# A change to a kernel

A Trainium2 kernel in raw Bass for eight cores. Each change is traced through the code before it is run; then its result is given, and at the end why.

## The inputs

From the reference program:

~~~python
kernel_name = 'mk_macaron_d1_jaxref_r8_66164c'
_drawn_inputs = setup_inputs
def setup_inputs(seed: int=0):
    np.random.seed(seed)
    _w = jnp.asarray
    def _L0_attn_setup():
        import jax, jax.numpy as jnp
        import numpy as np
        B, S, E, H, D = (1, 256, 128, 16, 64)
        LAM_INIT = 0.8
        LN_EPS = 1e-05
        key = jax.random.key(seed)
        ks = jax.random.split(key, 6)
        w = 0.02
        return {'X': jax.random.normal(ks[0], (B, S, E), dtype=jnp.float32), 'Wq': jax.random.normal(ks[1], (H, E, 2 * D), dtype=jnp.float32) * w, 'bq': jnp.zeros((H, 2 * D), dtype=jnp.float32), 'Wk': jax.random.normal(ks[2], (H, E, 2 * D), dtype=jnp.float32) * w, 'bk': jnp.zeros((H, 2 * D), dtype=jnp.float32), 'Wv': jax.random.normal(ks[3], (H, E, D), dtype=jnp.float32) * w, 'bv': jnp.zeros((H, D), dtype=jnp.float32), 'Wo': jax.random.normal(ks[4], (H * D, E), dtype=jnp.float32) * w, 'bo': jnp.zeros((E,), dtype=jnp.float32), 'gamma': jnp.ones((E,), dtype=jnp.float32), 'beta': jnp.zeros((E,), dtype=jnp.float32), 'lam': jnp.float32(0.5)}
    _L0_attn_in = _L0_attn_setup()
    def _L0_ffn_setup():
        import jax, jax.numpy as jnp
        import numpy as np
        NUM_EXPERTS = 8
        HIDDEN = 128
        FFN = 512
        BATCH = 2
        SEQ = 256
        key = jax.random.key(seed)
        k_x, k_g, k_u, k_d = jax.random.split(key, 4)
        scale_in = 1.0 / np.sqrt(HIDDEN)
        scale_mid = 1.0 / np.sqrt(FFN)
        return {'hidden_states': jax.random.normal(k_x, (BATCH, SEQ, HIDDEN), dtype=jnp.float32), 'Wg': jax.random.normal(k_g, (NUM_EXPERTS, HIDDEN, FFN), dtype=jnp.float32) * scale_in, 'Wu': jax.random.normal(k_u, (NUM_EXPERTS, HIDDEN, FFN), dtype=jnp.float32) * scale_in, 'Wd': jax.random.normal(k_d, (NUM_EXPERTS, FFN, HIDDEN), dtype=jnp.float32) * scale_mid}
    _L0_ffn_in = _L0_ffn_setup()
    _d = {'L0_attn_X': _L0_attn_in['X'], 'L0_attn_Wq': _L0_attn_in['Wq'], 'L0_attn_bq': _L0_attn_in['bq'], 'L0_attn_Wk': _L0_attn_in['Wk'], 'L0_attn_bk': _L0_attn_in['bk'], 'L0_attn_Wv': _L0_attn_in['Wv'], 'L0_attn_bv': _L0_attn_in['bv'], 'L0_attn_Wo': _L0_attn_in['Wo'], 'L0_attn_bo': _L0_attn_in['bo'], 'L0_attn_gamma': _L0_attn_in['gamma'], 'L0_attn_beta': _L0_attn_in['beta'], 'L0_attn_lam': _L0_attn_in['lam'], 'L0_ffn_Wg': _L0_ffn_in['Wg'], 'L0_ffn_Wu': _L0_ffn_in['Wu'], 'L0_ffn_Wd': _L0_ffn_in['Wd']}
    _x0 = _d['L0_attn_X']
    _d['L0_attn_X'] = jax.random.normal(jax.random.fold_in(jax.random.key(seed), 1), (8, 512, 128), dtype=_x0.dtype)
    del _x0
    return _d
def setup_inputs(seed=0):
    import zlib
    import numpy as np
    out = dict(_drawn_inputs(seed))
    spreads = {'L0_attn_bq': (0.0, 0.8),
     'L0_attn_bk': (0.0, 2.0),
     'L0_attn_bv': (0.0, 0.672),
     'L0_attn_bo': (0.0, 0.27),
     'L0_attn_gamma': (1.0, 0.577),
     'L0_attn_beta': (0.0, 0.605)}
    factors = {'L0_attn_Wq': 8.0, 'L0_attn_Wk': 8.0, 'L0_attn_Wv': 7.524}
    for name, (base, spread) in spreads.items():
        noise = np.random.default_rng([zlib.crc32(name.encode()), seed]).standard_normal(out[name].shape)
        drawn = base * np.exp(spread * noise) if base else spread * noise
        out[name] = jnp.asarray(drawn.astype(out[name].dtype))
    for name, factor in factors.items():
        out[name] = (out[name] * factor).astype(out[name].dtype)
    return out
~~~

## The kernel

This version passes the check below. Parts that the changes do not touch are left out, as marked.

~~~python
from contextlib import ExitStack
import concourse.bass as bass
from concourse import mybir
F32 = mybir.dt.float32
F32R = mybir.dt.float32r
ALU = mybir.AluOpType
ACT = mybir.ActivationFunctionType
AX_X = mybir.AxisListType.X
P = 128
CORES = 8
LN_EPS = 1e-5
FFN_SCALE = 0.5
ATTN_SCALE = 1.0 - 0.8
DMA = 16
def f32(ap):
    return ap.bitcast(F32)
def three_pass(nc, out, w_hi, w_lo, m_hi, m_lo, start, stop, low_ready=None, same_group=False):
    nc.tensor.matmul(out, w_hi, m_hi, start=start, stop=False, skip_group_check=same_group)
    nc.tensor.matmul(out, w_lo, m_hi, start=False, stop=False, skip_group_check=same_group)
    if low_ready is not None:
        nc.tensor.wait_ge(*low_ready)
    return nc.tensor.matmul(out, w_hi, m_lo, start=False, stop=stop, skip_group_check=same_group)
def wait(engine, semaphore, count):
    if count > 0:
        engine.wait_ge(semaphore, count)
class Memory:
    def __init__(self, nc, ctx):
        self.nc, self.ctx = nc, ctx
    def sb(self, name, shape, dt=F32):
        return self.ctx.enter_context(self.nc.sbuf_tensor(name, shape, dt))
    def ps(self, name, shape):
        return self.ctx.enter_context(self.nc.psum_tensor(name, shape, F32))
    def sem(self, name):
        return self.ctx.enter_context(self.nc.semaphore(name))
def macaron(nc, X, Wq, bq, Wk, bk, Wv, bv, Wo, bo, gamma, beta, lam, Wg, Wu, Wd, out):
    with ExitStack() as ctx:
        program(nc, Memory(nc, ctx), ctx, X, Wq, bq, Wk, bk, Wv, bv, Wo, bo, gamma, beta, lam, Wg, Wu, Wd, out)
def program(nc, m, ctx, X, Wq, bq, Wk, bk, Wv, bv, Wo, bo, gamma, beta, lam, Wg, Wu, Wd, out):
    NE, E, F = Wg.shape
    S = X.shape[1]
    J = S // P
    H, _, D2 = Wq.shape
    D = Wv.shape[2]
    FC = F // P
    NC = NE * FC
    PASSES = 2
    PAIRS = H // 2
    QT = J
    SLOTS = H * QT
    SCORE_SCALE = D ** -0.5
    assert D2 == 2 * D == P and E == P and FC == 4 and SCORE_SCALE == 0.125 and H % 4 == 0
    RING = 2
    NH = 5
    KB, HB = 3, 4
    E1, E2 = 5, 4
    HALF_SLOTS = 4
    HALVES = 2
    HALF = J // HALVES
    HS = HALF * P
    ident = m.sb("ident", [P, P])
    x_a, x_b = m.sb("x_a", [P, J, E]), m.sb("x_b", [P, J, E])
    z, z_hi, z_lo = m.sb("z", [P, J, E]), m.sb("z_hi", [P, S], F32R), m.sb("z_lo", [P, S], F32R)
    bn, mv, rstd = m.sb("bn", [P, J, 6]), m.sb("mv", [P, J, 2]), m.sb("rstd", [P, J])
    var_eps, minus_half = m.sb("var_eps", [P, J]), m.sb("minus_half", [P, J])
    turn_T, y = m.sb("turn_T", [P, S]), m.sb("y", [P, J, E])
    act_warm = m.sb("act_warm", [P, 1])
    raw = [m.sb(f"raw_{n}", [P, RING, F]) for n in "gud"]
    w_hi = [m.sb(f"w{n}_hi", [P, RING, F], F32R) for n in "gud"]
    w_lo = [m.sb(f"w{n}_lo", [P, RING, F], F32R) for n in "gud"]
    wqk_hi, wqk_lo = m.sb("wqk_hi", [P, H, 2 * P], F32R), m.sb("wqk_lo", [P, H, 2 * P], F32R)
    wv_hi, wv_lo = m.sb("wv_hi", [P, H, D], F32R), m.sb("wv_lo", [P, H, D], F32R)
    wo_hi, wo_lo = m.sb("wo_hi", [P, PAIRS, E], F32R), m.sb("wo_lo", [P, PAIRS, E], F32R)
    bq_s, bk_s, bo_s = m.sb("bq_s", [P, H]), m.sb("bk_s", [P, H]), m.sb("bo_s", [P, 1])
    bv_s = m.sb("bv_s", [P, PAIRS])
    BIAS_ROWS = 2 * H + PAIRS + 1
    bias_rows = m.sb("bias_rows", [BIAS_ROWS, P])
    z8_hi, z8_lo = m.sb("z8_hi", [P, S], F32R), m.sb("z8_lo", [P, S], F32R)
    raw_lam, minus_lam, one_minus_lam = m.sb("raw_lam", [P, 1]), m.sb("minus_lam", [P, 1]), m.sb("one_minus_lam", [P, 1])
    gamma_b, beta_b = m.sb("gamma_b", [P, 1, E]), m.sb("beta_b", [P, 1, E])
    q_hi, q_lo = m.sb("q_hi", [P, KB, S], F32R), m.sb("q_lo", [P, KB, S], F32R)
    k_hi, k_lo = m.sb("k_hi", [P, KB, S], F32R), m.sb("k_lo", [P, KB, S], F32R)
    v_sb = m.sb("v_sb", [P, J, H, D])
    neg_max, sums, recips = m.sb("neg_max", [P, E1, 2]), m.sb("sums", [P, E1, 2]), m.sb("recips", [P, E1, 2])
    e1, e2 = m.sb("e1", [P, E1, S]), m.sb("e2", [P, E2, S])
    room = m.sb("room", [P, HB * J * S])
    probs_kq = room[:].rearrange("p (n k q) -> p n k q", n=HB, k=J)
    QK, V, O = H * 2 * P, H * D, PAIRS * E
    raw_qk = room[:, 0:QK].rearrange("p (h c) -> p h c", h=H)
    raw_v = room[:, QK:QK + V].rearrange("p (h d) -> p h d", h=H)
    raw_o = room[:, QK + V:QK + V + O].rearrange("p (g e) -> p g e", e=E)
    o_hi, o_lo = m.sb("o_hi", [P, S], F32R), m.sb("o_lo", [P, S], F32R)
    gate, hid = e1[:, 0:2], e1[:, 2:4]
    held = [t[:, n] for t in (k_hi, k_lo, q_hi, q_lo) for n in range(KB)]
    h_hi, h_lo = held[0:NH], held[NH:2 * NH]
    psA = [m.ps(f"psA{i}", [P, 2, S]) for i in range(2)]
    psT, psO, psY, psM = m.ps("psT", [P, J, P]), m.ps("psO", [P, S]), m.ps("psY", [P, S]), m.ps("psM", [P, S])
    psG, psU = [psA[0][:, n] for n in range(2)], [psA[1][:, n] for n in range(2)]
    psD = psY
    psH = [psM[:, 0:HS], psO[:, 0:HS]]
    tiles = [slice(half * HALF, (half + 1) * HALF) for half in range(HALVES)]
    cols = [slice(half * HS, (half + 1) * HS) for half in range(HALVES)]
    ident_done, out_done = m.sem("ident_done"), m.sem("out_done")
    x_in = [m.sem(f"x_in{half}") for half in range(HALVES)]
    loaded = [m.sem(f"loaded{s}") for s in range(RING)]
    first_in = [m.sem(f"first_in{k}") for k in range(3)]
    w_first_pool = m.sem("w_first_pool")
    w_hi_done, w_first, w_split, w_hi_dve = m.sem("w_hi_done"), m.sem("w_first"), m.sem("w_split"), m.sem("w_hi_dve")
    in_bias, in_rows, rows_turned, z8_done = m.sem("in_bias"), m.sem("in_rows"), m.sem("rows_turned"), m.sem("z8_done")
    a_hi_done, a_lo_done, bias_done = m.sem("a_hi_done"), m.sem("a_lo_done"), m.sem("bias_done")
    stats_done, mean_done, var_done, rstd_done = m.sem("stats_done"), m.sem("mean_done"), m.sem("var_done"), m.sem("rstd_done")
    z_done, zT_done, z_hi_done, z_lo_done = m.sem("z_done"), m.sem("zT_done"), m.sem("z_hi_done"), m.sem("z_lo_done")
    g_done, u_done, d_done = m.sem("g_done"), m.sem("u_done"), m.sem("d_done")
    gate_done, hid_done, h_hi_done, h_lo_done = m.sem("gate_done"), m.sem("hid_done"), m.sem("h_hi_done"), m.sem("h_lo_done")
    dT_copied, dT_back, x_done = m.sem("dT_copied"), m.sem("dT_back"), m.sem("x_done")
    m_filled, m_hi, m_read = m.sem("m_filled"), m.sem("m_hi"), m.sem("m_read")
    v_read_act, v_read_dve = m.sem("v_read_act"), m.sem("v_read_dve")
    scores, max_done, exp_done, recip_done = m.sem("scores"), m.sem("max_done"), m.sem("exp_done"), m.sem("recip_done")
    e1_scaled, e2_dve, e2_pool, probs_dve, probs_pool = (
        m.sem(n) for n in ("e1_scaled", "e2_dve", "e2_pool", "probs_dve", "probs_pool"))
    probs_T, copied_act, copied_dve = m.sem("probs_T"), m.sem("copied_act"), m.sem("copied_dve")
    pv_done, o_hi_done, o_lo_done, wo_done = m.sem("pv_done"), m.sem("o_hi_done"), m.sem("o_lo_done"), m.sem("wo_done")
    y_T_done, y_turned, y_scaled, residual_done, x2_done = (
        m.sem(n) for n in ("y_T_done", "y_turned", "y_scaled", "residual_done", "x2_done"))
    NORMS = [("z", 0, 0), ("z", 0, 1), ("z", 1, 0), ("z", 1, 1), ("y", 0, 0), ("y", 0, 1), ("z", 2, 0), ("z", 2, 1)]
    X_v, out_v = X[0].rearrange("(p j) e -> p j e", j=J), out[0].rearrange("(p j) e -> p j e", j=J)
    A_PIECES = [(kind, 4 * n, 4 * n + 4) for n in range(H // 4) for kind in "qk"]
    A_PIECES += [("v", 0, H // 2), ("v", H // 2, H), ("o", 0, PAIRS // 2), ("o", PAIRS // 2, PAIRS)]
    A_STEP = {FC * (2 + n // 2) + 1 + n % 2: piece for n, piece in enumerate(A_PIECES)}
    a_in = [m.sem(f"a_in{n}") for n in range(len(A_PIECES))]
    ROW_LOADS, BIASES = 4, 3
    TURN_ROWS, TAKE_ROWS = 12, 14
    def piece_of(piece):
        kind, first, end = piece
        at = slice(first, end)
        if kind == "v":
            return raw_v[:, at], wv_hi[:, at], wv_lo[:, at]
        if kind == "o":
            return raw_o[:, at], wo_hi[:, at], wo_lo[:, at]
        cols = slice(0, P) if kind == "q" else slice(P, 2 * P)
        return raw_qk[:, at, cols], wqk_hi[:, at, cols], wqk_lo[:, at, cols]
    DOWN = 4
    IDLE_TURNS = [(16, 2, 7), (22, 3, 7), (45, 2, 7)]
    def chunk(w, g):
        return w[:, g // FC % RING, g % FC * P:(g % FC + 1) * P]
    def split_due(f, c):
        e, r = divmod(c, FC)
        u = NE * f + e + 1
        return (u, (0, 1, None, 2)[r]) if c < NC and r != 2 and e > 0 and u < PASSES * NE else None
    def loads(u):
        return 3 * DMA * (u // RING + u % RING)
    def lo_count(u):
        return 3 * u
    FIRST = [("k", 0), ("k", 1), ("q", 0), ("q", 1)]
    FIRST_BANK = [psT[:].rearrange("p k q -> p (k q)"), psA[1][:, 0], psO[:], psM[:]]
    HV = H // 2
    M_AT = {2 * n + 1: ("v", n) for n in range(2 * J)}
    for h in range(H - 2):
        early = {H - 4: (0, 1), H - 3: (-1, 0)}.get(h, (0, 2))
        M_AT[h * QT + early[0]] = ("k", h + 2)
        M_AT[h * QT + early[1]] = ("q", h + 2)
    M_ORDER = FIRST + [M_AT[i] for i in sorted(M_AT)]
    M_HEADS = [use for use in M_ORDER if use[0] != "v"]
    def v_of(bank):
        return bank.rearrange("p (h d) -> p h d", d=D)
    def filled(use):
        return m_filled, M_ORDER.index(use) + 1
    def read(use):
        if use[0] == "v":
            on = on_vector(use)
            return (v_read_dve if on else v_read_act), sum(on_vector(("v", k)) == on for k in range(use[1] + 1))
        return m_read, M_HEADS.index(use) + 1
    V_ON_DVE = (1, 3, 5, 7)
    def on_vector(use):
        return use[1] in V_ON_DVE
    MIX, MIX_V, TURN, COPY, M_READ = 1, 3, 4, 5, 1
    WEIGH = [(13, 13), (15, 13), (17, 14), (19, 14)]
    O_HIGH, O_LOW, O_PROJECT = (20, 15), (21, 16), (22, 17)
    LAST = PAIRS - 1
    ORDER = [(h, qt) for h in range(2 * LAST) for qt in range(QT)] + [(2 * LAST + n, qt) for half in tiles for n in range(2) for qt in range(QT)[half]]
    TURNED_LAST, COPIED_LAST = SLOTS + 1, SLOTS + 2
    HALF_AT = (COPIED_LAST, COPIED_LAST + 1)
    LAST_O_HIGH, LAST_PROJECT, LAST_Y, LAST_TURN = 1, 2, 3, 3
    SPARE_T = SLOTS - HALF_SLOTS
    ATTN_STEPS = HALF_AT[1] + LAST_TURN + 1
    DVE_STEPS = COPIED_LAST + 1
    LATE_U = NE + 1
    LATE_STEP = {20: 0, 24: 1, 28: 2}
    def slot_due(i, lag):
        return i - lag if 0 <= i - lag < SLOTS else None
    def turned_at(i):
        return [s for s in range(SLOTS) if min(s + TURN, TURNED_LAST) == i]
    def copied_at(i):
        return [s for s in range(SLOTS) if min(s + COPY, COPIED_LAST) == i]
    def pair_due(i, lags):
        for g in range(LAST):
            if i == 2 * QT * g + lags[g == LAST - 1]:
                return g
        return None
    def bank_t(i):
        if i >= SPARE_T:
            n, bank = divmod(i - SPARE_T, 2)
            return psA[n][:, bank].rearrange("p (k q) -> p k q", q=P)
        return psT[:]
    def half_due(i, lag):
        return HALF_AT.index(i - lag) if i - lag in HALF_AT else None
    SCALED_V, SCALED_LESS, MIXED_V = (0, 2), (2,), (3,)
    COPIED_V = (SLOTS - 3, SLOTS - 1)
    def scaled_by_vector(i):
        return i == SLOTS - 1 or i % QT in SCALED_V and i % (2 * QT) not in SCALED_LESS
    def copied_by_vector(i):
        return i in COPIED_V
    def mixed_by_vector(i):
        return i % QT in MIXED_V
    def count(which, i):
        return sum(s % QT in which for s in range(i + 1))
    def pool_mixed(i):
        return i + 1 - count(MIXED_V, i)
    def e2_scaled(i):
        by_vector = sum(scaled_by_vector(s) for s in range(i + 1))
        return (e2_dve, by_vector) if scaled_by_vector(i) else (e2_pool, i + 1 - by_vector)
    def mixed(i):
        return (probs_dve, count(MIXED_V, i)) if mixed_by_vector(i) else (probs_pool, pool_mixed(i))
    block = ctx.enter_context(nc.Block())
    @block.sync
    def _(sp):
        def load_use(u):
            s = u % RING
            if u == RING:
                sp.wait_ge(w_first, 2)
                sp.wait_ge(w_first_pool, 1)
            elif u > RING:
                sp.wait_ge(w_split, lo_count(u - RING))
            sp.dma_start(raw[0][:, s], Wg[u % NE]).then_inc(loaded[s], DMA)
            sp.dma_start(raw[1][:, s], Wu[u % NE]).then_inc(loaded[s], DMA)
            sp.dma_start(raw[2][:, s].rearrange("p (c n) -> p c n", c=FC),
                         Wd[u % NE].rearrange("(c p) n -> p c n", p=P)).then_inc(loaded[s], DMA)
        def load_piece(n):
            kind, first, end = A_PIECES[n]
            at = slice(first, end)
            if kind == "v":
                sp.dma_start(raw_v[:, at], Wv[at].rearrange("h e d -> e h d")).then_inc(a_in[n], DMA)
            elif kind == "o":
                sp.dma_start(raw_o[:, at], Wo.rearrange("(g p) e -> p g e", p=P)[:, at]).then_inc(a_in[n], DMA)
            elif kind == "q":
                sp.dma_start(raw_qk[:, at, 0:P], Wq[at].rearrange("h e c -> e h c")).then_inc(a_in[n], DMA)
            else:
                sp.dma_start(raw_qk[:, at, P:2 * P], Wk[at].rearrange("h e c -> e h c")).then_inc(a_in[n], DMA)
        def load_rows():
            sp.dma_start(bias_rows[0:H], bq).then_inc(in_rows, DMA)
            sp.dma_start(bias_rows[H:2 * H], bk).then_inc(in_rows, DMA)
            sp.dma_start(bias_rows[2 * H:2 * H + PAIRS], bv.rearrange("(g n) d -> g (n d)", n=2)).then_inc(in_rows, DMA)
            sp.dma_start(bias_rows[2 * H + PAIRS:BIAS_ROWS], bo.rearrange("(a e) -> a e", a=1)).then_inc(in_rows, DMA)
        def load_biases():
            with nc.allow_non_contiguous_dma("one value for all partitions, once"):
                sp.dma_start(gamma_b[:, 0], gamma.rearrange("(a e) -> a e", a=1).to_broadcast([P, E])).then_inc(in_bias, DMA)
                sp.dma_start(beta_b[:, 0], beta.rearrange("(a e) -> a e", a=1).to_broadcast([P, E])).then_inc(in_bias, DMA)
                sp.dma_start(raw_lam[:], lam.rearrange("(a b) -> a b", a=1).to_broadcast([P, 1])).then_inc(in_bias, DMA)
        def load_x(half):
            sp.dma_start(x_a[:, tiles[half]], X_v[:, tiles[half]]).then_inc(x_in[half], DMA)
# ... lines 260 to 280 left out
    def _(pool):
        def norm_scale(norm):
            n, at = NORMS.index(norm), tiles[norm[2]]
            pool.wait_ge(var_done, n + 1)
            nc.gpsimd.tensor_tensor(rstd[:, at], var_eps[:, at], minus_half[:, at], ALU.pow).then_inc(rstd_done, 1)
        def split_low(u, k):
            if u == LATE_U:
                pool.wait_ge(w_hi_dve, k + 1)
            else:
                pool.wait_ge(w_hi_done, 3 * (u if u < LATE_U else u - 1) + k + 1)
            nc.gpsimd.tensor_tensor(w_lo[k][:, u % RING], raw[k][:, u % RING], f32(w_hi[k][:, u % RING]),
                                    ALU.subtract).then_inc(w_split, 1)
        def split_attention(n, piece):
            source, hi, lo = piece_of(piece)
            pool.wait_ge(a_hi_done, n + 1)
            nc.gpsimd.tensor_tensor(lo, source, f32(hi), ALU.subtract).then_inc(a_lo_done, 1)
        def feed_forward(f):
            for c in range(NC):
                if (due := split_due(f, c)) is not None:
                    split_low(*due)
                if f == 0 and c - 1 in A_STEP:
                    split_attention(A_PIECES.index(A_STEP[c - 1]), A_STEP[c - 1])
        def mix(i):
            r1, r2 = recips[:, i % E1, 0:1], recips[:, i % E1, 1:2]
            pool.wait_ge(recip_done, i + 1)
            if not mixed_by_vector(i):
                nc.gpsimd.tensor_scalar(e1[:, i % E1], e1[:, i % E1], r1, 1.0, ALU.mult, ALU.mult).then_inc(e1_scaled, 1)
            if not scaled_by_vector(i):
                nc.gpsimd.tensor_scalar(e2[:, i % E2], e2[:, i % E2], r2, minus_lam[:], ALU.mult, ALU.mult).then_inc(e2_pool, 1)
            if not mixed_by_vector(i):
                pool.wait_ge(e1_scaled, pool_mixed(i))
                pool.wait_ge(*e2_scaled(i))
                nc.gpsimd.tensor_tensor(e1[:, i % E1], e1[:, i % E1], e2[:, i % E2], ALU.add).then_inc(probs_pool, 1)
        nc.gpsimd.memset(ident[:], 0.0).then_inc(ident_done, 1)
        nc.gpsimd.memset(minus_half[:], -0.5).then_inc(ident_done, 1)
# ... lines 316 to 321 left out
        pool.wait_ge(w_hi_done, 2)
        nc.gpsimd.tensor_tensor(w_lo[1][:, 0], raw[1][:, 0], f32(w_hi[1][:, 0]), ALU.subtract).then_inc(w_first_pool, 1)
        for k in range(3):
            split_low(1, k)
# ... lines 326 to 328 left out
        pool.wait_ge(z_hi_done, 2 * HALVES)
        nc.gpsimd.tensor_scalar(z8_hi[:], f32(z_hi[:]), SCORE_SCALE, 1.0, ALU.mult, ALU.mult).then_inc(z8_done, 1)
        pool.wait_ge(z_lo_done, 2 * HALVES)
        nc.gpsimd.tensor_scalar(z8_lo[:], f32(z_lo[:]), SCORE_SCALE, 1.0, ALU.mult, ALU.mult).then_inc(z8_done, 1)
        for i in range(SLOTS + MIX):
            if (past := slot_due(i, MIX)) is not None:
# ... lines 335 to 341 left out
    def _(dve):
        def norm_stats(norm, part):
# ... lines 344 to 348 left out
            for j in range(J)[at]:
                last = nc.vector.bn_stats(bn[:, j], part(j))
            last.then_inc(stats_done, 1)
            dve.wait_ge(stats_done, n + 1)
            for j in range(J)[at]:
                last = nc.vector.bn_aggr(mv[:, j], bn[:, j])
            last.then_inc(mean_done, 1)
            dve.wait_ge(mean_done, n + 1)
            nc.vector.tensor_scalar(var_eps[:, at], mv[:, at, 1], LN_EPS, None, ALU.add).then_inc(var_done, 1)
        def norm_z(norm, part):
            dve.wait_ge(rstd_done, NORMS.index(norm) + 1)
            for j in range(J)[tiles[norm[2]]]:
                nc.vector.tensor_scalar(z[:, j], part(j), mv[:, j, 0:1], rstd[:, j:j + 1],
                                        ALU.subtract, ALU.mult).then_inc(z_done, 1)
        def low_z(n, half):
            dve.wait_ge(z_hi_done, HALVES * n + half + 1)
            nc.vector.tensor_tensor(z_lo[:, cols[half]], psH[half], f32(z_hi[:, cols[half]]), ALU.subtract).then_inc(z_lo_done, 1)
        def low_first(k):
            dve.wait_ge(w_hi_done, k + 1)
            nc.vector.tensor_tensor(w_lo[k][:, 0], raw[k][:, 0], f32(w_hi[k][:, 0]), ALU.subtract).then_inc(w_first, 1)
        def small_biases():
            dve.wait_ge(in_bias, BIASES * DMA)
            nc.vector.tensor_scalar(minus_lam[:], raw_lam[:], -1.0, None, ALU.mult).then_inc(bias_done, 1)
            nc.vector.tensor_scalar(gamma_b[:], gamma_b[:], ATTN_SCALE, None, ALU.mult).then_inc(bias_done, 1)
            nc.vector.tensor_scalar(one_minus_lam[:], raw_lam[:], -1.0, 1.0, ALU.mult, ALU.add).then_inc(bias_done, 1)
            dve.wait_ge(rows_turned, 1)
            nc.vector.tensor_scalar(bq_s[:], psT[:, 0, 0:H], SCORE_SCALE, None, ALU.mult).then_inc(bias_done, 1)
            nc.vector.tensor_copy(bk_s[:], psT[:, 0, H:2 * H]).then_inc(bias_done, 1)
            nc.vector.tensor_copy(bo_s[:], psT[:, 0, 2 * H + PAIRS:BIAS_ROWS]).then_inc(bias_done, 1)
            dve.wait_ge(bias_done, 6)
            nc.vector.tensor_scalar(bv_s[:], psT[:, 0, 2 * H:2 * H + PAIRS], one_minus_lam[:], None, ALU.mult).then_inc(bias_done, 1)
        def hidden(g):
            wait(dve, h_lo_done, g - 1)
            dve.wait_ge(gate_done, g + 1)
            dve.wait_ge(u_done, g + 1)
            nc.vector.tensor_tensor(hid[:, g % 2], psU[g % 2], gate[:, g % 2], ALU.mult).then_inc(hid_done, 1)
        def low_h(g):
            dve.wait_ge(h_hi_done, g + 1)
            nc.vector.tensor_tensor(h_lo[g % NH], hid[:, g % 2], f32(h_hi[g % NH]), ALU.subtract).then_inc(h_lo_done, 1)
        def feed_forward(f, x_from, x_to):
            for c in range(NC + 1):
                if c < NC:
                    hidden(NC * f + c)
                if c >= 1:
                    low_h(NC * f + c - 1)
                if f == 0 and c == TAKE_ROWS:
                    small_biases()
            for half in range(HALVES):
                at = tiles[half]
                dve.wait_ge(dT_back, HALVES * f + half + 1)
                nc.vector.scalar_tensor_tensor(x_to[:, at], psH[half].rearrange("p (j e) -> p j e", e=E), FFN_SCALE, x_from[:, at],
                                               ALU.mult, ALU.add).then_inc(x_done, 1)
        def low_m(use, psM_=psM[:]):
            kind, k = use
            dve.wait_ge(m_hi, M_HEADS.index(use) + 1)
            hi, lo, bias = (q_hi, q_lo, bq_s) if kind == "q" else (k_hi, k_lo, bk_s)
            nc.vector.scalar_tensor_tensor(lo[:, k % KB], psM_, bias[:, k:k + 1], f32(hi[:, k % KB]), ALU.add, ALU.subtract).then_inc(m_read, 1)
        def copy_v(use):
            half, st = divmod(use[1], J)
            dve.wait_ge(*filled(use))
            nc.vector.tensor_copy(v_sb[:, st, half * HV:(half + 1) * HV], v_of(psM[:])).then_inc(v_read_dve, 1)
        def maximum(i):
            for n in range(2):
                dve.wait_ge(scores, 2 * i + n + 1)
                nc.vector.tensor_reduce(neg_max[:, i % E1, n:n + 1], psA[i % 2][:, n], axis=AX_X, op=ALU.max, negate=True).then_inc(max_done, 1)
        def reciprocals(i):
            dve.wait_ge(exp_done, 2 * i + 2)
            nc.vector.reciprocal(recips[:, i % E1], sums[:, i % E1]).then_inc(recip_done, 1)
            if scaled_by_vector(i):
                dve.wait_ge(recip_done, i + 1)
                nc.vector.tensor_scalar(e2[:, i % E2], e2[:, i % E2], recips[:, i % E1, 1:2], minus_lam[:],
                                        ALU.mult, ALU.mult).then_inc(e2_dve, 1)
        def mix(i):
            dve.wait_ge(*e2_scaled(i))
            nc.vector.scalar_tensor_tensor(e1[:, i % E1], e1[:, i % E1], recips[:, i % E1, 0:1], e2[:, i % E2],
                                           ALU.mult, ALU.add).then_inc(probs_dve, 1)
        def copy_p(i):
            h, qt = ORDER[i]
            wait(dve, pv_done, (h - HB) // 2 + 1)
            dve.wait_ge(probs_T, i + 1)
            nc.vector.tensor_copy(probs_kq[:, h % HB, :, qt * P:(qt + 1) * P], bank_t(i)).then_inc(copied_dve, 1)
        def low_o(g):
            dve.wait_ge(o_hi_done, g + 1)
            nc.vector.scalar_tensor_tensor(o_lo[:], psO[:], bv_s[:, g:g + 1], f32(o_hi[:]), ALU.add, ALU.subtract).then_inc(o_lo_done, 1)
        def low_last_o(half):
            dve.wait_ge(o_hi_done, LAST + half + 1)
            nc.vector.scalar_tensor_tensor(o_lo[:, cols[half]], psH[half], bv_s[:, LAST:LAST + 1], f32(o_hi[:, cols[half]]), ALU.add, ALU.subtract).then_inc(o_lo_done, 1)
        def turned_y(j):
            half, n = divmod(j, HALF)
            return psH[half][:, n * P:(n + 1) * P]
        def output_stats(half):
            dve.wait_ge(y_turned, half + 1)
            norm_stats(("y", 0, half), turned_y)
        def scale_output(half):
            for j in range(J)[tiles[half]]:
                last = nc.vector.scalar_tensor_tensor(y[:, j], turned_y(j), mv[:, j, 0:1], gamma_b[:, 0], ALU.subtract, ALU.mult)
            last.then_inc(y_scaled, 1)
        def output(half):
            dve.wait_ge(rstd_done, NORMS.index(("y", 0, half)) + 1)
            dve.wait_ge(y_scaled, half + 1)
            for j in range(J)[tiles[half]]:
                last = nc.vector.scalar_tensor_tensor(x_a[:, j], y[:, j], rstd[:, j:j + 1], x_a[:, j], ALU.mult, ALU.add)
            last.then_inc(x2_done, 1)
        def attention():
            for half in range(HALVES):
                low_z(1, half)
            for use, bank in zip(FIRST[:-1], FIRST_BANK):
                low_m(use, bank)
            for i in range(DVE_STEPS):
                if i < SLOTS:
                    maximum(i)
                if i == 0:
                    low_m(FIRST[-1], FIRST_BANK[-1])
                if (past := slot_due(i, MIX)) is not None:
                    reciprocals(past)
                past = SLOTS - 1 if i == SLOTS else slot_due(i, MIX_V)
                if past is not None and mixed_by_vector(past) and (past < SLOTS - 1 or i == SLOTS):
                    mix(past)
                if (g := pair_due(i, O_LOW)) is not None:
                    low_o(g)
                if i - M_READ in M_AT:
                    use = M_AT[i - M_READ]
                    if use[0] != "v":
                        low_m(use)
                    elif on_vector(use):
                        copy_v(use)
                for past in copied_at(i):
                    if copied_by_vector(past):
                        copy_p(past)
                if i in LATE_STEP:
                    k = LATE_STEP[i]
                    dve.wait_ge(loaded[LATE_U % RING], loads(LATE_U))
                    nc.vector.tensor_copy(w_hi[k][:, LATE_U % RING], raw[k][:, LATE_U % RING]).then_inc(w_hi_dve, 1)
            nc.vector.scalar_tensor_tensor(x_a[:], beta_b[:].to_broadcast([P, J, E]), ATTN_SCALE, x_b[:],
                                           ALU.mult, ALU.add).then_inc(residual_done, 1)
            low_last_o(0)
            low_last_o(1)
            dve.wait_ge(residual_done, 1)
            output_stats(0)
            scale_output(0)
            output_stats(1)
            output(0)
            dve.wait_ge(x2_done, 1)
            norm_stats(("z", 2, 0), lambda j: x_a[:, j])
            scale_output(1)
            output(1)
            dve.wait_ge(x2_done, 2)
            norm_stats(("z", 2, 1), lambda j: x_a[:, j])
            for half in range(HALVES):
                norm_z(("z", 2, half), lambda j: x_a[:, j])
            for half in range(HALVES):
                low_z(2, half)
        def first_norms(n, x):
            for half in range(HALVES):
                norm_stats(("z", n, half), lambda j: x[:, j])
            for half in range(HALVES):
                norm_z(("z", n, half), lambda j: x[:, j])
# ... lines 506 to 518 left out
    def _(act):
        def split_high(u, k):
            if u == 0:
                act.wait_ge(first_in[k], DMA)
            else:
                act.wait_ge(loaded[u % RING], loads(u))
            wait(act, (g_done, u_done, d_done)[k], FC * (u - RING + 1))
            nc.scalar.activation(w_hi[k][:, u % RING], raw[k][:, u % RING], ACT.Copy).then_inc(w_hi_done, 1)
        def high_attention(n):
            source, hi, _lo = piece_of(A_PIECES[n])
            act.wait_ge(a_in[n], DMA)
            nc.scalar.activation(hi, source, ACT.Copy).then_inc(a_hi_done, 1)
        def high_z(n, half):
            act.wait_ge(zT_done, HALVES * n + half + 1)
            nc.scalar.activation(z_hi[:, cols[half]], psH[half], ACT.Copy).then_inc(z_hi_done, 1)
        def gates(g):
            wait(act, hid_done, g - 1)
            act.wait_ge(g_done, g + 1)
            nc.scalar.activation(gate[:, g % 2], psG[g % 2], ACT.Silu).then_inc(gate_done, 1)
        def high_h(g):
            wait(act, d_done, g - NH + 1)
            act.wait_ge(hid_done, g + 1)
            nc.scalar.activation(h_hi[g % NH], hid[:, g % 2], ACT.Copy).then_inc(h_hi_done, 1)
        def feed_forward(f):
            for c in range(NC + 1):
                if c < NC:
                    gates(NC * f + c)
                if c >= 1:
                    high_h(NC * f + c - 1)
                if (due := split_due(f, c)) is not None:
                    split_high(*due)
                if f == 0 and c in A_STEP:
                    high_attention(A_PIECES.index(A_STEP[c]))
            act.wait_ge(d_done, NC * (f + 1))
            for half in range(HALVES):
                nc.scalar.activation(turn_T[:, cols[half]], psD[:, cols[half]], ACT.Copy).then_inc(dT_copied, 1)
        def high_m(use, psM_=psM[:]):
            kind, k = use
            act.wait_ge(*filled(use))
            wait(act, scores, 2 * QT * (k - KB + 1))
            hi, bias = (q_hi, bq_s) if kind == "q" else (k_hi, bk_s)
            nc.scalar.activation(hi[:, k % KB], psM_, ACT.Identity, bias=bias[:, k:k + 1]).then_inc(m_hi, 1)
        def copy_v(use):
            half, st = divmod(use[1], J)
            act.wait_ge(*filled(use))
            nc.scalar.activation(v_sb[:, st, half * HV:(half + 1) * HV], v_of(psM[:]), ACT.Copy).then_inc(v_read_act, 1)
        def exps(i):
            wait(act, probs_T, i - E1 + 1)
            if i >= E2:
                act.wait_ge(*mixed(i - E2))
            for n, e in enumerate((e1[:, i % E1], e2[:, i % E2])):
                act.wait_ge(max_done, 2 * i + n + 1)
                nc.scalar.activation(e, psA[i % 2][:, n], ACT.Exp, bias=neg_max[:, i % E1, n:n + 1],
                                     accum_out=sums[:, i % E1, n:n + 1]).then_inc(exp_done, 1)
        def copy_p(i):
            h, qt = ORDER[i]
            wait(act, pv_done, (h - HB) // 2 + 1)
            act.wait_ge(probs_T, i + 1)
            nc.scalar.activation(probs_kq[:, h % HB, :, qt * P:(qt + 1) * P], bank_t(i), ACT.Copy).then_inc(copied_act, 1)
        def high_o(g):
            wait(act, wo_done, g)
            act.wait_ge(pv_done, g + 1)
            nc.scalar.activation(o_hi[:], psO[:], ACT.Identity, bias=bv_s[:, g:g + 1]).then_inc(o_hi_done, 1)
        def attention():
            act.wait_ge(bias_done, 7)
            for use, bank in zip(FIRST, FIRST_BANK):
                high_m(use, bank)
            for i in range(ATTN_STEPS):
                if i == COPY:
                    act.wait_ge(a_lo_done, len(A_PIECES))
                for past in copied_at(i):
                    if not copied_by_vector(past):
                        copy_p(past)
                if i - M_READ in M_AT:
                    use = M_AT[i - M_READ]
                    if use[0] != "v":
                        high_m(use)
                    elif not on_vector(use):
                        copy_v(use)
                if i < SLOTS:
                    exps(i)
                if (g := pair_due(i, O_HIGH)) is not None:
                    high_o(g)
                if (half := half_due(i, LAST_O_HIGH)) is not None:
                    act.wait_ge(wo_done, LAST)
                    act.wait_ge(pv_done, LAST + half + 1)
                    nc.scalar.activation(o_hi[:, cols[half]], psH[half], ACT.Identity, bias=bv_s[:, LAST:LAST + 1]).then_inc(o_hi_done, 1)
                if (half := half_due(i, LAST_Y)) is not None:
                    act.wait_ge(wo_done, LAST + half + 1)
                    nc.scalar.activation(turn_T[:, cols[half]], psY[:, cols[half]], ACT.Identity, bias=bo_s[:]).then_inc(y_T_done, 1)
            nc.scalar.activation(act_warm[:], ident[:, 0:1], ACT.Silu)
        act.wait_ge(ident_done, 3)
# ... lines 611 to 626 left out
    def _(pe):
        def keep_clock(turns):
            for _ in range(turns):
                nc.tensor.matmul(psT[:, 0], ident[:], ident[:], start=True, stop=True, is_transpose=True)
        def transpose_z(n):
            if n == 1:
                pe.wait_ge(bias_done, 7)
            for half in range(HALVES):
                keep_clock(IDLE_TURNS[n][half])
                for j in range(HALF):
                    pe.wait_ge(z_done, J * n + half * HALF + j + 1)
                    last = nc.tensor.matmul(psH[half][:, j * P:(j + 1) * P], z[:, half * HALF + j], ident[:], start=True, stop=True,
                                            is_transpose=True)
                last.then_inc(zT_done, 1)
        def gate_up(g, low_ready):
            wait(pe, gate_done, g - 1)
            three_pass(nc, psG[g % 2], chunk(w_hi[0], g), chunk(w_lo[0], g), z_hi[:], z_lo[:], True, True, low_ready).then_inc(g_done, 1)
            if g == 0:
                pe.wait_ge(w_first_pool, 1)
            wait(pe, hid_done, g - 1)
            three_pass(nc, psU[g % 2], chunk(w_hi[1], g), chunk(w_lo[1], g), z_hi[:], z_lo[:], True, True).then_inc(u_done, 1)
        def down(g):
            if g == 0:
                pe.wait_ge(w_first, 2)
            elif g % FC == 0:
                pe.wait_ge(w_split, lo_count(g // FC))
            pe.wait_ge(h_lo_done, g + 1)
            three_pass(nc, psD[:], chunk(w_hi[2], g), chunk(w_lo[2], g), h_hi[g % NH], h_lo[g % NH],
                       g % NC == 0, g % NC == NC - 1).then_inc(d_done, 1)
        def feed_forward(f, n):
            keep_clock(IDLE_TURNS[n][HALVES])
            pe.wait_ge(z_hi_done, HALVES * (n + 1))
            for c in range(NC + DOWN):
# ... lines 660 to 668 left out
                if f == 0 and c == TURN_ROWS:
                    pe.wait_ge(in_rows, ROW_LOADS * DMA)
                    nc.tensor.matmul(psT[:, 0, 0:BIAS_ROWS], bias_rows[:], ident[0:BIAS_ROWS, 0:BIAS_ROWS], start=True, stop=True,
                                     is_transpose=True).then_inc(rows_turned, 1)
            for half in range(HALVES):
                pe.wait_ge(dT_copied, HALVES * f + half + 1)
                turn_back(half).then_inc(dT_back, 1)
        def turn_back(half):
            for j in range(HALF):
                last = nc.tensor.matmul(psH[half][:, j * P:(j + 1) * P], turn_T[:, half * HS + j * P:half * HS + (j + 1) * P], ident[:],
                                        start=True, stop=True, is_transpose=True)
            return last
        def fill_m(use, psM_=psM[:], low_ready=None):
            kind, k = use
            if kind == "v":
                half, st = divmod(k, J)
                at, heads = slice(st * P, (st + 1) * P), slice(half * HV, (half + 1) * HV)
                last = three_pass(nc, psM_, z_hi[:, at], z_lo[:, at], wv_hi[:, heads].rearrange("p h d -> p (h d)"),
                                  wv_lo[:, heads].rearrange("p h d -> p (h d)"), True, True)
            else:
                at = slice(0, P) if kind == "q" else slice(P, 2 * P)
                hi, lo = (z8_hi, z8_lo) if kind == "q" else (z_hi, z_lo)
                last = three_pass(nc, psM_, wqk_hi[:, k, at], wqk_lo[:, k, at], hi[:], lo[:], True, True, low_ready)
            last.then_inc(m_filled, 1)
        def score(i):
            h, qt = ORDER[i]
            at, n = slice(qt * P, (qt + 1) * P), h % KB
            if qt == 0:
                pe.wait_ge(*read(("k", h)))
                pe.wait_ge(*read(("q", h)))
            wait(pe, exp_done, 2 * (i - 1))
            for step, (q, k) in enumerate(((q_hi, k_hi), (q_lo, k_hi), (q_hi, k_lo))):
                for softmax, rows in enumerate((slice(0, D), slice(D, P))):
                    last = nc.tensor.matmul(psA[i % 2][:, softmax], q[rows, n, at], k[rows, n], start=step == 0, stop=step == 2)
                    if step == 2:
                        last.then_inc(scores, 1)
        def wait_copied(slots):
            by_vector = sum(copied_by_vector(s) for s in range(slots))
            wait(pe, copied_dve, by_vector)
            wait(pe, copied_act, slots - by_vector)
        def transpose_p(i):
            if i >= SPARE_T:
                pe.wait_ge(exp_done, 2 * (SLOTS - 1 + (i - SPARE_T) // 2))
            else:
                wait_copied(i)
            pe.wait_ge(*mixed(i))
            for kt in range(J):
                last = nc.tensor.matmul(bank_t(i)[:, kt], e1[:, i % E1, kt * P:(kt + 1) * P], ident[:], start=True, stop=True, is_transpose=True)
            last.then_inc(probs_T, 1)
        def weigh_v(g, kt):
            if kt == 0:
                wait(pe, o_lo_done, g)
                wait_copied(2 * QT * (g + 1))
            for head in range(2):
                h = 2 * g + head
                last = nc.tensor.matmul(psO[head * D:(head + 1) * D], v_sb[:, kt, h], probs_kq[:, h % HB, kt],
                                        start=(kt == 0), stop=(kt == J - 1))
            if kt == J - 1:
                last.then_inc(pv_done, 1)
        def weigh_last(half):
            if half == 0:
                pe.wait_ge(*read(M_ORDER[-1]))
            else:
                pe.wait_ge(o_lo_done, LAST)
            wait_copied(SLOTS - 2 * QT + 2 * HALF * (half + 1))
            for kt in range(J):
                for head in range(2):
                    h = 2 * LAST + head
                    last = nc.tensor.matmul(psH[half][head * D:(head + 1) * D], v_sb[:, kt, h], probs_kq[:, h % HB, kt, cols[half]],
                                            start=(kt == 0), stop=(kt == J - 1))
            last.then_inc(pv_done, 1)
        def project_last(half):
            if half == 1:
                pe.wait_ge(y_T_done, 1)
            pe.wait_ge(o_lo_done, LAST + half + 1)
            three_pass(nc, psY[:, cols[half]], wo_hi[:, LAST], wo_lo[:, LAST], o_hi[:, cols[half]], o_lo[:, cols[half]],
                       False, True, same_group=half == 1).then_inc(wo_done, 1)
        def project_o(g):
            pe.wait_ge(o_lo_done, g + 1)
            three_pass(nc, psY[:], wo_hi[:, g], wo_lo[:, g], o_hi[:], o_lo[:], g == 0, g == PAIRS - 1).then_inc(wo_done, 1)
        def attention():
            pe.wait_ge(a_lo_done, len(A_PIECES))
            keep_clock(IDLE_TURNS[1][HALVES])
            pe.wait_ge(z_hi_done, 2 * HALVES)
            for n, use in enumerate(FIRST):
                if use == ("q", 0):
                    pe.wait_ge(z8_done, 1)
                fill_m(use, FIRST_BANK[n], {("k", 0): (z_lo_done, 2 * HALVES), ("q", 0): (z8_done, 2)}.get(use))
            score(0)
            for i in range(ATTN_STEPS):
                if i + 1 < SLOTS:
                    score(i + 1)
                for past in turned_at(i):
                    transpose_p(past)
                if i in M_AT:
                    pe.wait_ge(*read(M_ORDER[M_ORDER.index(M_AT[i]) - 1]))
                    fill_m(M_AT[i])
                for kt, lag in enumerate(WEIGH):
                    if (g := pair_due(i, lag)) is not None:
                        weigh_v(g, kt)
                if (g := pair_due(i, O_PROJECT)) is not None:
                    project_o(g)
                if i in HALF_AT:
                    weigh_last(HALF_AT.index(i))
                if (half := half_due(i, LAST_TURN)) is not None:
                    pe.wait_ge(y_T_done, half + 1)
                    turn_back(half).then_inc(y_turned, 1)
                if (half := half_due(i, LAST_PROJECT)) is not None:
                    project_last(half)
# ... lines 778 to 784 left out
_INS = ["L0_attn_X", "L0_attn_Wq", "L0_attn_bq", "L0_attn_Wk", "L0_attn_bk", "L0_attn_Wv", "L0_attn_bv", "L0_attn_Wo",
        "L0_attn_bo", "L0_attn_gamma", "L0_attn_beta", "L0_attn_lam", "L0_ffn_Wg", "L0_ffn_Wu", "L0_ffn_Wd"]
def kernel(**inputs):
# ... lines 788 to 793 left out
    for name in _INS:
# ... lines 795 to 799 left out
        args.append(nc.dram_tensor(f"in_{name}_dram", shape, _mybir.dt.from_np(a.dtype), kind="ExternalInput").ap())
    x = arrays.pop("in_L0_attn_X_dram")
    out = nc.dram_tensor("out_0_dram", (1,) + x.shape[1:], _mybir.dt.float32, kind="ExternalOutput").ap()
# ... lines 803 to 806 left out
~~~

## The check

Each version is built for the chip and then run in the instruction-level simulator with its race detector on. The run must end, and the outputs must be finite and agree with the reference within bounds. A version can fail by a data race, a semaphore race, a deadlock, NaN or inf, wrong values, a read of memory that it has not written, or a refusal by the build. The simulator fills memory that was never written with NaN and refuses most reads of bytes that still belong to an earlier tile. The race detector takes semaphore waits and drains, with what follows from them, as order. Queue order serves between TensorE's matmuls and transposes, except in the row-tile case below; on another engine it does not order a compute instruction's write after an earlier compute instruction's read, whatever the distance. It also counts as data races, when nothing orders them, two engines on one PSUM bank and 32-partition quadrant, reads included; two matmuls from different row tiles of one tiling mode into one bank and quadrant; and two Pool instructions in which different Q7 cores both read or both write the same 16 partitions, the cores being counted from each operand's start partition. A wait on an engine's compute instruction covers its earlier compute instructions. Most reads of SBUF or PSUM bytes last written under another tensor's name are refused, padding included.

## Change 1, to the kernel above

~~~diff
--- before.py
+++ after.py
@@ -77,8 +77,8 @@
     z8_hi, z8_lo = m.sb("z8_hi", [P, S], F32R), m.sb("z8_lo", [P, S], F32R)
     raw_lam, minus_lam, one_minus_lam = m.sb("raw_lam", [P, 1]), m.sb("minus_lam", [P, 1]), m.sb("one_minus_lam", [P, 1])
     gamma_b, beta_b = m.sb("gamma_b", [P, 1, E]), m.sb("beta_b", [P, 1, E])
-    q_hi, q_lo = m.sb("q_hi", [P, KB, S], F32R), m.sb("q_lo", [P, KB, S], F32R)
-    k_hi, k_lo = m.sb("k_hi", [P, KB, S], F32R), m.sb("k_lo", [P, KB, S], F32R)
+    h_room = m.sb("h_room", [P, 2 * KB, S], F32R)
+    q_s, k_s = m.sb("q_s", [P, KB, S]), m.sb("k_s", [P, KB, S])
     v_sb = m.sb("v_sb", [P, J, H, D])
     neg_max, sums, recips = m.sb("neg_max", [P, E1, 2]), m.sb("sums", [P, E1, 2]), m.sb("recips", [P, E1, 2])
     e1, e2 = m.sb("e1", [P, E1, S]), m.sb("e2", [P, E2, S])
@@ -90,7 +90,7 @@
     raw_o = room[:, QK + V:QK + V + O].rearrange("p (g e) -> p g e", e=E)
     o_hi, o_lo = m.sb("o_hi", [P, S], F32R), m.sb("o_lo", [P, S], F32R)
     gate, hid = e1[:, 0:2], e1[:, 2:4]
-    held = [t[:, n] for t in (k_hi, k_lo, q_hi, q_lo) for n in range(KB)]
+    held = [h_room[:, n] for n in range(2 * KB)] + [o_hi[:], o_lo[:], z8_hi[:], z8_lo[:]]
     h_hi, h_lo = held[0:NH], held[NH:2 * NH]
     psA = [m.ps(f"psA{i}", [P, 2, S]) for i in range(2)]
     psT, psO, psY, psM = m.ps("psT", [P, J, P]), m.ps("psO", [P, S]), m.ps("psY", [P, S]), m.ps("psM", [P, S])
@@ -112,7 +112,7 @@
     g_done, u_done, d_done = m.sem("g_done"), m.sem("u_done"), m.sem("d_done")
     gate_done, hid_done, h_hi_done, h_lo_done = m.sem("gate_done"), m.sem("hid_done"), m.sem("h_hi_done"), m.sem("h_lo_done")
     dT_copied, dT_back, x_done = m.sem("dT_copied"), m.sem("dT_back"), m.sem("x_done")
-    m_filled, m_hi, m_read = m.sem("m_filled"), m.sem("m_hi"), m.sem("m_read")
+    m_filled, k_read, q_read = m.sem("m_filled"), m.sem("k_read"), m.sem("q_read")
     v_read_act, v_read_dve = m.sem("v_read_act"), m.sem("v_read_dve")
     scores, max_done, exp_done, recip_done = m.sem("scores"), m.sem("max_done"), m.sem("exp_done"), m.sem("recip_done")
     e1_scaled, e2_dve, e2_pool, probs_dve, probs_pool = (
@@ -168,7 +168,7 @@
         if use[0] == "v":
             on = on_vector(use)
             return (v_read_dve if on else v_read_act), sum(on_vector(("v", k)) == on for k in range(use[1] + 1))
-        return m_read, M_HEADS.index(use) + 1
+        return (k_read if use[0] == "k" else q_read), sum(kind == use[0] for kind, _ in M_HEADS[0:M_HEADS.index(use) + 1])
     V_ON_DVE = (1, 3, 5, 7)
     def on_vector(use):
         return use[1] in V_ON_DVE
@@ -398,11 +398,11 @@
                 dve.wait_ge(dT_back, HALVES * f + half + 1)
                 nc.vector.scalar_tensor_tensor(x_to[:, at], psH[half].rearrange("p (j e) -> p j e", e=E), FFN_SCALE, x_from[:, at],
                                                ALU.mult, ALU.add).then_inc(x_done, 1)
-        def low_m(use, psM_=psM[:]):
-            kind, k = use
-            dve.wait_ge(m_hi, M_HEADS.index(use) + 1)
-            hi, lo, bias = (q_hi, q_lo, bq_s) if kind == "q" else (k_hi, k_lo, bk_s)
-            nc.vector.scalar_tensor_tensor(lo[:, k % KB], psM_, bias[:, k:k + 1], f32(hi[:, k % KB]), ALU.add, ALU.subtract).then_inc(m_read, 1)
+        def take_q(use, psM_=psM[:]):
+            _, k = use
+            dve.wait_ge(*filled(use))
+            wait(dve, scores, 2 * QT * (k - KB + 1))
+            nc.vector.tensor_scalar(q_s[:, k % KB], psM_, bq_s[:, k:k + 1], None, ALU.add).then_inc(q_read, 1)
         def copy_v(use):
             half, st = divmod(use[1], J)
             dve.wait_ge(*filled(use))
@@ -452,13 +452,12 @@
         def attention():
             for half in range(HALVES):
                 low_z(1, half)
-            for use, bank in zip(FIRST[:-1], FIRST_BANK):
-                low_m(use, bank)
+            take_q(FIRST[2], FIRST_BANK[2])
             for i in range(DVE_STEPS):
                 if i < SLOTS:
                     maximum(i)
                 if i == 0:
-                    low_m(FIRST[-1], FIRST_BANK[-1])
+                    take_q(FIRST[3], FIRST_BANK[3])
                 if (past := slot_due(i, MIX)) is not None:
                     reciprocals(past)
                 past = SLOTS - 1 if i == SLOTS else slot_due(i, MIX_V)
@@ -468,9 +467,9 @@
                     low_o(g)
                 if i - M_READ in M_AT:
                     use = M_AT[i - M_READ]
-                    if use[0] != "v":
-                        low_m(use)
-                    elif on_vector(use):
+                    if use[0] == "q":
+                        take_q(use)
+                    elif use[0] == "v" and on_vector(use):
                         copy_v(use)
                 for past in copied_at(i):
                     if copied_by_vector(past):
@@ -552,12 +551,11 @@
             act.wait_ge(d_done, NC * (f + 1))
             for half in range(HALVES):
                 nc.scalar.activation(turn_T[:, cols[half]], psD[:, cols[half]], ACT.Copy).then_inc(dT_copied, 1)
-        def high_m(use, psM_=psM[:]):
-            kind, k = use
+        def take_k(use, psM_=psM[:]):
+            _, k = use
             act.wait_ge(*filled(use))
             wait(act, scores, 2 * QT * (k - KB + 1))
-            hi, bias = (q_hi, bq_s) if kind == "q" else (k_hi, bk_s)
-            nc.scalar.activation(hi[:, k % KB], psM_, ACT.Identity, bias=bias[:, k:k + 1]).then_inc(m_hi, 1)
+            nc.scalar.activation(k_s[:, k % KB], psM_, ACT.Identity, bias=bk_s[:, k:k + 1]).then_inc(k_read, 1)
         def copy_v(use):
             half, st = divmod(use[1], J)
             act.wait_ge(*filled(use))
@@ -581,8 +579,8 @@
             nc.scalar.activation(o_hi[:], psO[:], ACT.Identity, bias=bv_s[:, g:g + 1]).then_inc(o_hi_done, 1)
         def attention():
             act.wait_ge(bias_done, 7)
-            for use, bank in zip(FIRST, FIRST_BANK):
-                high_m(use, bank)
+            take_k(FIRST[0], FIRST_BANK[0])
+            take_k(FIRST[1], FIRST_BANK[1])
             for i in range(ATTN_STEPS):
                 if i == COPY:
                     act.wait_ge(a_lo_done, len(A_PIECES))
@@ -591,9 +589,9 @@
                         copy_p(past)
                 if i - M_READ in M_AT:
                     use = M_AT[i - M_READ]
-                    if use[0] != "v":
-                        high_m(use)
-                    elif not on_vector(use):
+                    if use[0] == "k":
+                        take_k(use)
+                    elif use[0] == "v" and not on_vector(use):
                         copy_v(use)
                 if i < SLOTS:
                     exps(i)
@@ -696,12 +694,11 @@
             if qt == 0:
                 pe.wait_ge(*read(("k", h)))
                 pe.wait_ge(*read(("q", h)))
+            if i == 1:
+                pe.wait_ge(*read(FIRST[1]))
             wait(pe, exp_done, 2 * (i - 1))
-            for step, (q, k) in enumerate(((q_hi, k_hi), (q_lo, k_hi), (q_hi, k_lo))):
-                for softmax, rows in enumerate((slice(0, D), slice(D, P))):
-                    last = nc.tensor.matmul(psA[i % 2][:, softmax], q[rows, n, at], k[rows, n], start=step == 0, stop=step == 2)
-                    if step == 2:
-                        last.then_inc(scores, 1)
+            for softmax, rows in enumerate((slice(0, D), slice(D, P))):
+                nc.tensor.matmul(psA[i % 2][:, softmax], q_s[rows, n, at], k_s[rows, n], start=True, stop=True).then_inc(scores, 1)
         def wait_copied(slots):
             by_vector = sum(copied_by_vector(s) for s in range(slots))
             wait(pe, copied_dve, by_vector)
~~~

### Trace

1. The diff, in order.
   - SBUF: `q_hi, q_lo, k_hi, k_lo` go. `h_room` [P, 8, 512] F32R and `q_s, k_s` [P, 3, 512] F32 come in.
   - `held` becomes 8 `h_room` rows plus `o_hi, o_lo, z8_hi, z8_lo`.
   - Semaphores `m_hi, m_read` become `k_read, q_read`, and `read` counts per kind.
   - DVE: `low_m` becomes `take_q`, called for FIRST[2], FIRST[3] and each later q.
   - ACT: `high_m` becomes `take_k`, for k only.
   - PE `score`: a new wait at i == 1, and six F32R matmuls become two F32 matmuls, each incrementing `scores`.

2. Space. Four tensors of 6144 B (24576) become 16384 + 2 * 6144 = 28672, a growth of 4096 B per partition. Total in bytes:
   - ident 512, x 4096, z group 6144, statistics and small norms 192, turn_T and y 4096, act_warm 4: 15044.
   - raw, w_hi, w_lo 36864; wqk 32768; wv 8192; wo 8192: 101060.
   - biases 164, bias_rows 512, z8 4096, lam 12, gamma and beta 1024: 106868.
   - q/k/h 28672, v_sb 16384, neg_max group 120, e1 and e2 18432, room 32768, o 4096: 207340.

   The Trainium skill's SBUF page gives 224 - 16, or about 208 KiB. The remainder is about 5,500 B, and rounding the few tiny tensors up costs only some hundreds. It fits.

3. `held`. With NH = 5, `h_hi` is h_room 0..4 and `h_lo` is h_room 5, 6, 7, `o_hi`, `o_lo`. The z8 entries at 10 and 11 are never reached. All are F32R [P, 512], as the down matmul needs.
   Does `o_hi` clash between phases? In the first feed-forward PE reads it in `down`; ACT's `act.wait_ge(d_done, NC * (f + 1))` precedes the attention writes of `o_hi`. DVE's `o_lo` write follows `o_hi_done` and DVE's own wait on `dT_back`.
   In the second pass the first DVE write of `o_hi` is at g = 33 (33 % 5 = 3). `low_h` runs behind `dve.wait_ge(u_done, g + 1)` from `hidden(33)`, a PE matmul issued after `project_last`, so its completion covers that read. g = 34 does the same for `o_lo`. Reuse inside a pass stays behind `d_done` through `high_h`. The names are unchanged, so no stale-name read arises.

4. The per-kind counts. M_ORDER begins k0, k1, q0, q1, then k2 (i=0), v0 (1), q2 (2), v1 (3), k3 (4), v2 (5), q3 (6). `read(("q", 0))` is `q_read` 1, `read(("k", 1))` is `k_read` 2, `read(("q", 15))` is `q_read` 16. DVE takes q in that order and ACT takes k in that order. Each semaphore has one incrementing engine, so the thresholds name unique increments.

5. First banks. k0 is in psT, k1 in psA[1][:,0], q0 in psO, q1 in psM.
   Can `score(1)` overwrite k1 while ACT reads it? `score(0)` now proves only `k_read` 1 and `q_read` 1. The added `if i == 1: pe.wait_ge(*read(FIRST[1]))` demands `k_read` 2 before the write into psA[1].
   psT is next written by `transpose_p(0)`, after `k_read` 1. psO is next written by `weigh_v(0, 0)` at i = 13, after `q_read` 1. psM is refilled with k2 at i = 0, after `read` of q1, `q_read` 2. So every bank is released by its single reader.

6. Later psM uses. Each fill waits on `read` of the previous use, and each taker on `filled(use)`. For k15 (filled at 51) and q15 (filled at 52): q15's fill waits `k_read` 16, and `weigh_last(0)` waits `q_read` 16 before it writes psM. No two engines share the bank at once. The v copies are each waited for by the next fill, so `weigh_v` at 13 onwards still follows them; none of those waits went through the removed semaphores.

7. Ring reuse of `q_s` and `k_s`. `take_q(3)` overwrites slot 0 after `scores` ≥ 2 * 4 * 1 = 8, all of head 0. k15 and q15 wait for 8 * 13 = 104, heads 0..12, and slot 0 was last used by head 12. The interleaved ORDER starts only at slot 56. Both row halves count towards `scores`, so the rows from D to P are included. Within a score each matmul increments once, 2 per slot, matching `2 * i + n + 1` in `maximum`. Can the second half's increment arrive before the first? The skill's TensorE page says MATMULs complete in program order, so the counts 2i+1 and 2i+2 keep their meaning.

8. The new matmuls. Operands are both F32: `q_s[rows, n, at]` 64x128 and `k_s[rows, n]` 64x512. Output is 512 fp32, one bank. The rows start at 0 and 64, legal row positions. Row tile 0 writes only psA[..][:,0] and row tile 64 only psA[..][:,1], separate 2 KiB banks, so the skill's PSUM rule against different row tiles in one bank is met. `start=True, stop=True` means nothing is accumulated from stale bits. Re-use at i is behind `exp_done` 2 * (i - 1), and `exps` itself waits on `max_done`. F32 operands are already used in `weigh_v`, so the dtype alone gives the builder no printed reason to refuse. Precision is that of F32 rather than a three-part split, so values should not get worse.

9. `take_q` operands. One PSUM tensor and one fp32 [P, 1] scalar, 4-byte output to SBUF. Is DVE's own write of `bq_s` ordered before? `dve.wait_ge(bias_done, 6)` in `small_biases` covers that fourth increment. `take_k` uses `bk_s` behind ACT's `bias_done` 7. `q_s` and `k_s` have no earlier owner, and `score` waits on both before reading.

10. Deadlock search.
    - Start: DVE takes q0 after PE's four fills, which wait on z and z8 only. PE then runs score(0) (needs q0, k0) and score(1) (needs k1). DVE's `maximum(0)` needs score(0), then q1 is taken, which frees PE's fill of k2.
    - Step 1: ACT takes k2 before `exps(1)`; PE's score(2) needs `exps(0)` only.
    - Step 3: DVE takes q2, filled at PE 2 after ACT's step 2 read of v0.
    - Step 7: DVE's q3 wait of 8 is met by score(3), issued at PE 2.
    - Step 53: q15's 104 is met by score(51), issued at PE 50.

    PE's transposes at i need the mix of slot i - 4, which DVE does at step i - 1 at latest. Every wait points backwards.

11. Lost orderings. DVE formerly waited on ACT through `m_hi`. The remaining cross-uses carry their own waits: e1/e2 by `exp_done` and `mixed`, neg_max by the `exp_done` in `reciprocals`, o_hi by `o_hi_done`. The left-out lines 660 to 668 drive the feed-forward loop; nothing printed there depends on the renamed semaphores.

12. Weighing. No fault was found. The riskiest new access is score(1)'s write over k1 in psA[1][:,0], and the added `pe.wait_ge(*read(FIRST[1]))` closes it. Residual doubt lies in the builder's view of F32 row-tiled matmuls and in the 5.5 KiB of remaining space. The forecast is that the version passes.

Verdict before the run: it passes the check (chance of passing: 89 in 100).

### Result

The version passed the check. It also gave the right result on a Trainium2 chip.

## Why change 1 passed

A near version failed with a data race:

~~~text
PsumBankConflict: PSUM bank conflict (core 0): PE WRITE(psA1) and the earlier Activation READ(psA1) both use PSUM bank 2, partitions 0-31, and nothing orders them: the earlier instruction is Activation instruction #113 and engine PE is only synchronized with Activation instructions through #112.
Prior Instruction I-1948 : ACT Activation wait:S[m_filled]>=2 out=[dt.float32@k_s_set+512:[[1536, 128], [1, 512]]] in=[dt.float32@psA1_set:[[1024, 128], [1, 512]], dt.float32@bk_s_set+1:[[16, 128], [1, 1]], 1, 0] func=ActivationFunctionType.Identity  update:S[k_read]++1
[cut]
~~~

From that version to this one:

~~~diff
--- before.py
+++ after.py
@@ -695,4 +695,6 @@
                 pe.wait_ge(*read(("k", h)))
                 pe.wait_ge(*read(("q", h)))
+            if i == 1:
+                pe.wait_ge(*read(FIRST[1]))
             wait(pe, exp_done, 2 * (i - 1))
             for softmax, rows in enumerate((slice(0, D), slice(D, P))):
~~~

k1 is filled into `psA[1][:, 0]`, the bank that `score(1)` overwrites. Only ACT's `take_k(FIRST[1], FIRST_BANK[1])` reads it there.

Before the change, `score(0)` waited on `read(("q", 0))`, which was `m_read` 3. DVE's k1 `low_m` was increment 2 of that counter and waited on ACT's `m_hi`, so PE was behind both k1 readers. With split counters, `score(0)` proves only `k_read` 1 and `q_read` 1, and DVE's q0 says nothing about ACT's k1. At i = 1 `qt` is not 0, and `wait(pe, exp_done, 2 * (i - 1))` asks for 0, so it emits nothing. The added `pe.wait_ge(*read(FIRST[1]))` asks for `k_read` 2, which ACT posts when it finishes reading k1.

The near version lacks just those two lines. Its message shows ACT #113 reading `psA1_set` into `k_s_set+512`, which is k1, with PE synchronized only through #112. The printed part of the message leaves out the PE instruction; in the code the next PE write to that bank after k1's fill is the first matmul of `score(1)`.

The deciding rule is the PSUM skill page's and the check's: two engines on one bank and quadrant need an order. The page says an overlap raises `PSUM_COLLISION`; the near version on a chip is not run.

The trace in hindsight. Step 5 decided it: it found `score(1)` over k1 and the wait for `k_read` 2.

False details:
- Step 1, "`h_room` [P, 8, 512]": `KB` is 3, so `2 * KB` is 6 rows.
- Step 2, "a growth of 4096 B": six rows are 12288 B, and 12288 + 2 * 6144 = 24576, the same as before.
- Step 2, "statistics and small norms 192": they are 96 + 32 + 16 + 16 + 16 = 176. With both corrections the total is 203228 and about 9,600 B remain, so the 5.5 KiB of step 12 is wrong too.
- Step 3, the layout of `held`: it has 10 entries, and `h_lo` is h_room 5, `o_hi`, `o_lo`, `z8_hi`, `z8_lo`, so both z8 entries are reached. In the second pass DVE first writes `o_lo` at g = 32, the z8 pair at 33 and 34, and `o_hi` at 36, all still behind `u_done`. Step 3 did not trace z8; Pool rewrites it for the attention only after `z_hi_done` 4.
- Step 6, "`weigh_v` at 13 onwards still follows them": v7 is filled only at i = 15; at 13 `weigh_v` needs v0 only.
- Step 10, "DVE takes q0 after PE's four fills": `filled(("q", 0))` is `m_filled` 3.
- Step 10, fills that "wait on z and z8 only": `pe.wait_ge(a_lo_done, len(A_PIECES))` comes first.
- Step 10, the mix of slot i - 4 "which DVE does": DVE mixes only the slots with i % 4 == 3 (`MIXED_V`), and Pool mixes the others. At i = 65 PE turns slots 61 to 63, not one slot.

Step 11 named lines 660 to 668 as left out. The pass settles its doubts over space and F32 row-tiled matmuls in the build.

To carry over. When one completion counter is split by engine, list every wait on the old counter that also covered other uses. For each PSUM bank borrowed as scratch, check that its next writer still waits for that bank's own reader.
